# A change to a kernel

A Trainium2 kernel in raw Bass for eight cores. Each change is traced through the code before it is run; then its result is given, and at the end why.

## The inputs

From the reference program:

~~~python
kernel_name = 'mk_conv_preact_d2_conv_nchw384_r4_d43596'
_drawn_inputs = setup_inputs
def setup_inputs(seed: int=0):
    np.random.seed(seed)
    _w = jnp.asarray
    def _rec_inputs():
        import jax
        import jax.numpy as jnp
        _gk = jax.random.key(seed)
        x = -0.0001538 + 1 * jax.random.normal(jax.random.fold_in(_gk, 1), (16, 96, 32, 32), jnp.float32)
        return x
    x = _rec_inputs()
    def _L0_conv_setup():
        import jax, jax.numpy as jnp
        import numpy as np
        B, C, H, W = (16, 96, 32, 32)
        NUM_HEADS = 8
        HEAD_DIM = C // NUM_HEADS
        SCALE = HEAD_DIM ** (-0.5)
        key = jax.random.key(seed)
        k0, k1, k2, k3 = jax.random.split(key, 4)
        s = 0.02
        return {'x': jax.random.normal(k0, (B, C, H, W), dtype=jnp.float32), 'w_qkv': jax.random.normal(k1, (3 * C, C), dtype=jnp.float32) * s, 'w_proj': jax.random.normal(k2, (C, C), dtype=jnp.float32) * s, 'b_proj': jax.random.normal(k3, (C,), dtype=jnp.float32) * s}
    _L0_conv_all = _L0_conv_setup()
    _L0_conv_in = {k: v for k, v in _L0_conv_all.items() if k in ('w_qkv', 'w_proj', 'b_proj')}
    del _L0_conv_all
    def _L1_conv_setup():
        import jax, jax.numpy as jnp
        import numpy as np
        B, C, H, W = (32, 96, 28, 28)
        E, HID, K = (4, 96, 2)
        key = jax.random.key(seed)
        ks = jax.random.split(key, 5)
        x = jax.random.normal(ks[0], (B, C, H, W), jnp.float32)
        gate_w = jax.random.normal(ks[1], (C, E), jnp.float32) * 0.02
        gate_b = jnp.zeros((E,), jnp.float32)
        w1 = jax.random.normal(ks[2], (E, HID, C), jnp.float32) * 0.02
        b1 = jnp.zeros((E, HID), jnp.float32)
        w2 = jax.random.normal(ks[3], (E, C, HID), jnp.float32) * 0.02
        b2 = jnp.zeros((E, C), jnp.float32)
        return {'x': x, 'gate_w': gate_w, 'gate_b': gate_b, 'w1': w1, 'b1': b1, 'w2': w2, 'b2': b2}
    _L1_conv_all = _L1_conv_setup()
    _L1_conv_in = {k: v for k, v in _L1_conv_all.items() if k in ('gate_w', 'gate_b', 'w1', 'b1', 'w2', 'b2')}
    del _L1_conv_all
    return {'x': x, 'L0_conv_w_qkv': _L0_conv_in['w_qkv'], 'L0_conv_w_proj': _L0_conv_in['w_proj'], 'L0_conv_b_proj': _L0_conv_in['b_proj'], 'L1_conv_gate_w': _L1_conv_in['gate_w'], 'L1_conv_gate_b': _L1_conv_in['gate_b'], 'L1_conv_w1': _L1_conv_in['w1'], 'L1_conv_b1': _L1_conv_in['b1'], 'L1_conv_w2': _L1_conv_in['w2'], 'L1_conv_b2': _L1_conv_in['b2']}
def setup_inputs(seed=0):
    import zlib
    import numpy as np
    out = dict(_drawn_inputs(seed))
    spreads = {'L1_conv_gate_b': (0.0, 0.8), 'L1_conv_b1': (0.0, 0.324), 'L1_conv_b2': (0.0, 0.1)}
    factors = {'L0_conv_w_qkv': 8.0,
     'L0_conv_w_proj': 8.0,
     'L0_conv_b_proj': 3.049,
     'L1_conv_gate_w': 8.0}
    for name, (base, spread) in spreads.items():
        noise = np.random.default_rng([zlib.crc32(name.encode()), seed]).standard_normal(out[name].shape)
        drawn = base * np.exp(spread * noise) if base else spread * noise
        out[name] = jnp.asarray(drawn.astype(out[name].dtype))
    for name, factor in factors.items():
        out[name] = (out[name] * factor).astype(out[name].dtype)
    return out
~~~

## The kernel

This version passes the check below. Parts that the changes do not touch are left out, as marked.

~~~python
import struct
from contextlib import ExitStack
import concourse.bass as bass
from concourse import mybir
ALU = mybir.AluOpType
ACT = mybir.ActivationFunctionType
AX = mybir.AxisListType
F32 = mybir.dt.float32
BF16 = mybir.dt.bfloat16
I32 = mybir.dt.int32
CORES = 8
B, C, H, W = 16, 96, 32, 32
OWN = B // CORES
OTHERS = B - OWN
PASSES = OTHERS // OWN
N = H * W
NH, D = 8, 12
HG = 4
UNITS = NH // HG
GROUP = D * HG
SCALE = float(D) ** -0.5
P = 128
HALF = 512
HALVES = N // HALF
KT = N // P
QT = HALF // P
PARTS = 3
PAIRS = PARTS * PARTS * D
ROWS = PAIRS + PARTS
ONES0 = 96
VW = 32
LW = VW // UNITS
DW = NH * HALF // P
E, HID, K = 4, 96, 2
BLK = E * HID // P
SHARE = P // E
TWO_ONES = struct.unpack("f", struct.pack("I", 0x3F803F80))[0]
GRP = 3
EPS = 1e-5
LEAST = -3.0e38
DURING_SEARCH = OWN
GUESS = 0x5F3759DF
NEWTON_STEPS = 3
ROUNDS = 2 * OWN
STEPS = KT * UNITS * HALVES
ALL = OWN * STEPS
UNIT = KT
NUNITS = ALL // UNIT
HSTEPS = UNITS * KT
LEAD = 11
SLOTS = ALL + LEAD
SHARED = HG * QT
MAXIMA = tuple((u, 0, QT, UNIT * u) for u in range(NUNITS))
SC, MXB, ACC, MISC = 0, 3, 6, 7
ROT = 3
PAD_BANKS = (SC, SC + 1, SC + 2)
PIECE_BANKS = (MXB + 2, ACC, ACC, ACC)
SECOND_BANKS = (SC, SC + 1, SC + 2, ACC)
SECOND = {UNIT: (0,), UNIT + 1: (1,), UNIT + 2: (2, 3)}
FIRST_MEANS = -5
def share(t):
    return max(m for m, (_, _, _, first) in enumerate(MAXIMA) if first <= t)
def steps_end(m):
    _, _, tiles, first = MAXIMA[m]
    return first + tiles * UNIT // QT
def attended(slot):
    return slot - LEAD if slot >= LEAD else None
def searched(t):
    return SHARED + HG * (t - UNIT)
LATE = HG * (ALL - LEAD)
LATE_RING = (SC, SC + 1, SC + 2, MXB, MXB + 1, MXB + 2)
SCORE_BANKS = [SC + i % ROT for i in range(LATE)] + [
    LATE_RING[(LATE % ROT + n) % len(LATE_RING)] for n in range(HG * LEAD)]
def tile_before(i):
    before = [n for n in range(i) if SCORE_BANKS[n] == SCORE_BANKS[i]]
    if before:
        return before[-1], None
    last = [m for m in range(searched(ALL)) if MXB + m % ROT == SCORE_BANKS[i]]
    return None, last[-1] if last else None
def acc_slot(hh):
    return LEAD + HSTEPS * (hh + 1)
STATS = acc_slot(1) + 13
NORM = STATS + 2
GATE = ALL + 1
HIDDEN_SLOTS = tuple(slot for slot in range(GATE + 1, GATE + 8) if slot != acc_slot(2) + 8)
TURN = HIDDEN_SLOTS[-1] + 1
TAIL = ((None, 1, 0, 0), (SLOTS, 1, 0, 1), (SLOTS + 0.5, 1, 0, 0), (SLOTS + 1, 0, 2, 1), (SLOTS + 2, 1, 0, 1),
        (SLOTS + 3, 2, 0, 3), (SLOTS + 4, 0, 0, 0))
LAST_SHARES = (slice(0, HALF // 2), slice(HALF // 2, HALF))
Y_BANKS = (MXB, MXB + 1, MXB + 2, ACC, MXB)
REDO_NORM, REDO_COEF, REDO_TURN, REDO_COPY, REDO_HALF = range(5)
HIDDEN, RELU, SPREAD, WEIGH, MIX, ADD = range(6)
REDO = REDO_HALF + 6 * HALVES
def redo(b, what, half=None):
    return REDO * b + what if half is None else REDO * b + REDO_HALF + 6 * half + what
def misc_jobs(mixing):
    at = {}
    def put(slot, *job):
        at.setdefault(slot, []).append(job)
    for r in range(OWN):
        put(FIRST_MEANS + 2 * r, "mean", r)
        put(FIRST_MEANS + 2 * r + 1, "dev", r)
    for m in range(len(MAXIMA)):
        put(steps_end(m), "max", m)
    for i in range(2):
        put(UNIT - 2 + i, "v", 0, i)
        put(UNIT + 1 + i, "v", 1, i)
    for hh in range(OWN * HALVES - 1):
        put(acc_slot(hh) + 8, "proj", hh)
    put(NORM, "mean", OWN)
    put(NORM + 2, "dev", OWN)
    put(GATE, "gate", 0)
    if mixing:
        for i, slot in enumerate(HIDDEN_SLOTS):
            put(slot, "hidden", i)
        put(TURN, "turn", 0)
    put(SLOTS, "den")
    put(SLOTS + 0.5, "inverse den")
    put(SLOTS + 1, "proj", OWN * HALVES - 1)
    put(SLOTS + 2, "mean", OWN + 1)
    put(SLOTS + 3, "dev", OWN + 1)
    put(SLOTS + 4, "gate", 1)
    if mixing:
        put(SLOTS + 5, "turn", 1)
        for half in range(HALVES):
            put(SLOTS + 6 + half, "spread", 1, half)
    put(SLOTS + 8, "count")
    ordered = [job for slot in sorted(at) for job in at[slot]]
    return at, {job: n for n, job in enumerate(ordered)}
def wait(eng, sem, value):
    if value > 0:
        eng.wait_ge(sem, value)
def search_place(t, i):
    _, tile, tiles, first = MAXIMA[share(t)]
    h, r = divmod(HG * (t - first) + i, tiles * HALVES)
    return h, tile + r // HALVES, r % HALVES
def attention_mixture_kernel(nc, x, x_rest, wqk, wv, wp, gw, gb, w1, b1, w2, b2, b2_tiles, ident, gavg, spread_den,
                             one_row, expert_rows, out):
    with ExitStack() as ctx:
        def sb(name, shape, dt=F32):
            return ctx.enter_context(nc.sbuf_tensor(name, shape, dt))
        def fixed(name):
            return ctx.enter_context(nc.semaphore(name))
        pass_sems = []
        def sem(name):
            pass_sems.append(fixed(name))
            return pass_sems[-1]
        ps = ctx.enter_context(nc.psum_tensor("ps", [P, 8, HALF], F32))
        X = sb("X", [C, OWN, N])
        xn = sb("xn", [C, OWN, N])
        Qs = sb("Qs", [P, OWN, HALVES, UNITS, HG, HALF], BF16)
        Ks = sb("Ks", [P, OWN, UNITS, HG, N], BF16)
        V = [sb(f"V{i}", [P, KT, NH, VW]) for i in range(OWN)]
        qkf = sb("qkf", [C, 2, N])
        rest = qkf[:].rearrange("c w (i n) -> c (w i) n", n=HALF)
        parts_all = sb("parts_all", [P, 2, PARTS, N], BF16)
        parts = parts_all[0:C]
        probs = sb("probs", [P, 2, HG, HALF])
        acc_sb = [sb(f"acc_sb{i}", [P, HALF]) for i in range(HALVES)]
        den = [sb(f"den{i}", [P, HALF]) for i in range(HALVES)]
        lc = [sb(f"lc{i}", [P, DW]) for i in range(HALVES)]
        den_t = sb("den_t", [P, QT * NH])
        den_rows = sb("den_rows", [P, QT * P])
        on = [sb(f"on{i}", [P, HALF]) for i in range(HALVES)]
        q0, k1, kd = on[0], den[0], den[1]
        raise_by = probs[:].rearrange("p t h n -> p (t h) n")
        MR = HG * QT
        hm = [sb(f"hm{i}", [P, HG, QT, HALVES]) for i in range(2)]
        negm = [sb(f"negm{i}", [P, MR]) for i in range(2)]
        mts = sb("mts", [MR, P])
        mparts = sb("mparts", [MR, PARTS, P], BF16)
        identity = sb("identity", [P, P])
        gavg_sb = sb("gavg_sb", [C, C])
        wqk_sb = sb("wqk_sb", [C, 2, C])
        wv_sb = sb("wv_sb", [C, C])
        wp_sb = sb("wp_sb", [P, C])
        gw_sb = sb("gw_sb", [C, E])
        gb_sb = sb("gb_sb", [P, E])
        w1_sb = sb("w1_sb", [C, E * HID])
        b1_sb = sb("b1_sb", [P, BLK])
        w2_sb = sb("w2_sb", [P, BLK, C])
        b2_sb = sb("b2_sb", [C, E])
        b2_sum = sb("b2_sum", [C, 1])
        spread_sb = sb("spread_sb", [P, P])
        one_row_sb = sb("one_row_sb", [KT, KT, C])
        ones = sb("ones", [P, P])
        warm = sb("warm", [P, P + HALF], BF16)
        tables = sb("tables", [P, 2])
        stats = sb("stats", [C, ROUNDS, HALVES, 6])
        mv = sb("mv", [C, ROUNDS, 2])
        gm = sb("gm", [C, ROUNDS, 2])
        dev, var, sd, nt, sc, bi = (sb(n, [C, ROUNDS]) for n in ("dev", "var", "sd", "nt", "sc", "bi"))
        gl, ge, sel, found = (sb(n, [P, OWN, KT, E]) for n in ("gl", "ge", "sel", "found"))
        top = sb("top", [P, OWN, K, KT])
        wts = sb("wts", [P, OWN, K, KT])
        gt = sb("gt", [P, OWN, KT])
        scale = sb("scale", [P, OWN, KT])
        scale_t = sb("scale_t", [KT, OWN, P])
        pres = sb("pres", [P, OWN, K, E])
        flags = sb("flags", [P, K * E])
        raised = sb("raised", [P, K * E])
        least = sb("least", [P, 1])
        complete = sb("complete", [P, 1], I32)
        scale_c = qkf
        res = sb("res", [C, OWN, N])
        hdn = [m[:, 0:BLK * N].rearrange("p (k n) -> p k n", k=BLK) for m in (
            parts_all[:].rearrange("p i k n -> p (i k n)").bitcast(F32), probs[:].rearrange("p t h n -> p (t h n)"))]
        own_x = sb("own_x", [C, OWN, N])
        own_sc, own_bi = sb("own_sc", [C, OWN]), sb("own_bi", [C, OWN])
        own_wts = sb("own_wts", [P, OWN, K, KT])
        coef = [sb(f"coef{k}", [P, E, KT]) for k in range(K)]
        coef_t = sb("coef_t", [E * KT, P])
        expert_sb = sb("expert_sb", [E * KT, KT, P])
        b2_tiles_sb = sb("b2_tiles_sb", [E * KT, KT, C])
        q_dram = nc.dram_tensor("q_scratch", (OWN, HALVES, PARTS, UNITS, D, HG * HALF), BF16).ap()
        k_dram = nc.dram_tensor("k_scratch", (OWN, PARTS, UNITS, D, HG * N), BF16).ap()
        r_dram = nc.dram_tensor("r_scratch", (HALVES, NH, HALF), F32).ap()
        queue = nc.dram_tensor("queue", (OTHERS, C, N), F32).ap()
        queue_next = nc.dram_tensor("queue_next", (OTHERS - OWN, C, N), F32).ap()
        w_mean, w_qk, w_in = fixed("w_mean"), fixed("w_qk"), fixed("w_in")
        key_ones, v_zero, set_up, chain_s = fixed("key_ones"), fixed("v_zero"), fixed("set_up"), fixed("chain_s")
        warm_set, flags_ready = fixed("warm_set"), fixed("flags_ready")
        stored = fixed("stored")
        arrived = fixed("arrived")
        go = {n: fixed(f"go_{n}") for n in ("pe", "act", "dve", "pool")}
        queued, shifted = fixed("queued"), sem("shifted")
        saved, more_in, redone, stored_again = fixed("saved"), fixed("more_in"), fixed("redone"), fixed("stored_again")
        x_in = [[sem(f"x_in{b}{i}") for i in range(HALVES)] for b in range(OWN)]
        chain_v, chain_p = sem("chain_v"), sem("chain_p")
        gn_in, gn_sd, gn_out = sem("gn_in"), sem("gn_sd"), sem("gn_out")
        newton_in, newton_out = sem("newton_in"), sem("newton_out")
        xn_first, xn_ready = [sem(f"xn_first{i}") for i in range(HALVES)], sem("xn_ready")
        pad_mm, q0_ready, k1_ready, kd_ready = sem("pad_mm"), sem("q0_ready"), sem("k1_ready"), sem("kd_ready")
        differ, raised_by = sem("differ"), sem("raised_by")
        first_mm, first_hi, first_rest = sem("first_mm"), sem("first_hi"), sem("first_rest")
        first_mid, first_mid_p, first_parts = sem("first_mid"), sem("first_mid_p"), sem("first_parts")
        second_mm, second_out, parts_ready = sem("second_mm"), sem("second_out"), sem("parts_ready")
        k_out = [[sem(f"k_out{b}{k}") for k in range(PARTS)] for b in range(OWN)]
        q_out = [[sem(f"q_out{b}{i}") for i in range(HALVES)] for b in range(OWN)]
        k_in = [[sem(f"k_in{b}{g}") for g in range(UNITS)] for b in range(OWN)]
# ... lines 241 to 244 left out
        mrow_in = [sem(f"mrow_in{i}") for i in range(2)]
        st_ready, exp_done, pv_done, acc_out = sem("st_ready"), sem("exp_done"), sem("pv_done"), sem("acc_out")
        lc_in, rl_ready, r_out, l_in = sem("lc_in"), sem("rl_ready"), sem("r_out"), sem("l_in")
        den_ready, on_ready = sem("den_ready"), sem("on_ready")
# ... lines 249 to 254 left out
        PIECES = ((1, 0), (1, 1), (0, 0), (0, 1))
        K_PIECES, Q_PIECES = (0, 1), (2, 3)
        WEIGHTS = ((wv_sb, wv), (identity, ident), (wp_sb, wp), (gw_sb, gw), (w1_sb, w1), (b1_sb, b1), (w2_sb, w2),
                   (b2_sb, b2), (spread_sb, spread_den), (one_row_sb, one_row))
        W_ALL = 16 * (len(WEIGHTS) + 1)
        WEIGHTS_MORE = ((expert_sb, expert_rows), (b2_tiles_sb, b2_tiles))
        def q_stored(b, half):
            return 16 * PARTS if (b, half) == (0, 0) else 16
        def unit(u):
            b, i = divmod(u, HALVES * UNITS)
            return b, i // UNITS, i % UNITS
# ... lines 266 to 268 left out
            def store_k(b, k):
                sp.dma_start(k_dram[b, k].rearrange("g d (h n) -> (g d h) n", n=N), parts[:, 1, k]).then_inc(
                    k_out[b][k], 16)
            def store_q_part(b, half, k):
                sp.dma_start(q_dram[b, half, k].rearrange("g d (h n) -> (g d h) n", n=HALF),
                             parts[:, 0, k, half * HALF:(half + 1) * HALF]).then_inc(q_out[b][half], 16)
            def store_q(b, half):
                sp.dma_start(q_dram[b, half].rearrange("k g d (h n) -> (g d h) k n", n=HALF),
                             parts[:, 0, :, half * HALF:(half + 1) * HALF]).then_inc(q_out[b][half], 16)
            def load_k(b, g, k):
                sp.wait_ge(k_out[b][k], 16)
                sp.dma_start(Ks[k * PARTS * D:(k + 1) * PARTS * D, b, g].rearrange("p h n -> p (h n)"),
                             k_dram[b, k, g].unsqueeze(1).broadcast_to([D, PARTS, HG * N])).then_inc(k_in[b][g], 16)
            def load_q(b, half, g):
                sp.wait_ge(q_out[b][half], q_stored(b, half))
                for c in range(PARTS):
                    sp.dma_start(Qs[c * PARTS * D:(c + 1) * PARTS * D, b, half, g].rearrange("p h n -> p (h n)"),
                                 q_dram[b, half, :, g].rearrange("k d n -> d k n")).then_inc(q_in[b][half][g], 16)
# ... lines 287 to 293 left out
            def collect_den(hh):
                half = hh % HALVES
                sp.wait_ge(acc_out, hh + 1)
                sp.dma_start(lc[half][:], acc_sb[half][D:P:LW, :]).then_inc(lc_in, 16)
            def spread_den_rows(hh):
                half = hh % HALVES
                sp.wait_ge(rl_ready, hh + 1)
                sp.dma_start(r_dram[half].rearrange("h (c w) -> (h c) w", w=DW), lc[half][:]).then_inc(r_out, 16)
                sp.wait_ge(r_out, 16 * (hh + 1))
                sp.dma_start(den[half][:], r_dram[half].unsqueeze(1).broadcast_to([NH, LW, HALF])).then_inc(l_in, 16)
# ... lines 304 to 337 left out
            def store_half(half):
                sp.wait_ge(first_parts, len(PIECES))
                store_q(0, half)
            def load_half(half):
                for g in range(UNITS):
                    load_q(0, half, g)
# ... lines 344 to 359 left out
            def load_image(b, src):
                for half in range(HALVES):
                    cols = slice(half * HALF, (half + 1) * HALF)
                    sp.dma_start(X[:, b, cols], src[b, :, cols]).then_inc(x_in[b][half], 16)
# ... lines 364 to 405 left out
        def _(pe):
            def run_pass(mixing):
                jobs, number = misc_jobs(mixing)
                def turn(*job):
                    wait(pe, misc_out, number[job])
                def mean(r):
                    if r == 0:
                        pe.wait_ge(w_mean, 16)
                    pe.wait_ge(gn_in, 2 * r + 1)
                    turn("mean", r)
                    pe.matmul(ps[0:C, MISC, 0:2], gavg_sb[:], mv[:, r], start=True, stop=True).then_inc(misc_ready, 1)
                def dev_(r):
                    pe.wait_ge(gn_in, 2 * r + 2)
                    turn("dev", r)
                    pe.matmul(ps[0:C, MISC, 0:1], gavg_sb[:], dev[:, r:r + 1],
                              start=True, stop=True).then_inc(misc_ready, 1)
                def keep_warm(n, bank):
                    for _ in range(n):
                        pe.matmul(ps[:, bank, :], warm[:, 0:P], warm[:, P:], start=True, stop=True)
# ... lines 425 to 431 left out
                def project_first(i):
                    which, half = PIECES[i]
                    if i in Q_PIECES:
                        pe.wait_ge(first_rest, i)
                    pe.matmul(ps[0:C, PIECE_BANKS[i], :], wqk_sb[:, which, :], xn[:, 0, half * HALF:(half + 1) * HALF],
                              start=True, stop=True).then_inc(first_mm, 1)
                def difference(n):
                    qt, j = divmod(n, HG)
                    if n == 0:
                        pe.wait_ge(q0_ready, 1)
                        pe.wait_ge(k1_ready, 1)
                        pe.wait_ge(kd_ready, 1)
                    wait(pe, raised_by, n - ROT + 1)
                    pe.matmul(ps[:, SC + n % ROT, :], q0[VW * j:VW * j + D, qt * P:(qt + 1) * P],
                              kd[VW * j:VW * j + D, :], start=True, stop=True).then_inc(differ, 1)
                def score_half(n):
                    qt, j = divmod(n, HG)
                    if MXB + n % ROT == PIECE_BANKS[0] and n < ROT:
                        pe.wait_ge(first_rest, 1)
                    wait(pe, max_done, n - ROT + 1)
                    pe.matmul(ps[:, MXB + n % ROT, :], q0[VW * j:VW * j + D, qt * P:(qt + 1) * P],
                              k1[VW * j:VW * j + D, :], start=True, stop=True).then_inc(mx_ready, 1)
                def v(b, i):
# ... lines 455 to 458 left out
                    for k in range(n):
                        kt = i * n + k
                        mm = pe.matmul(ps[:, MISC, k * C:(k + 1) * C], xn[:, b, kt * P:(kt + 1) * P], wv_sb[:],
                                       start=True, stop=True)
                    mm.then_inc(misc_ready, 1)
                def project_second(i):
                    which, half = PIECES[i]
                    pe.wait_ge(xn_ready, 1)
                    if i == 0:
                        pe.wait_ge(raised_by, SHARED)
                        pe.wait_ge(first_rest, len(PIECES))
                    pe.matmul(ps[0:C, SECOND_BANKS[i], :], wqk_sb[:, which, :], xn[:, 1, half * HALF:(half + 1) * HALF],
                              start=True, stop=True).then_inc(second_mm, 1)
                def max_(m):
                    rows = HG * MAXIMA[m][2]
                    pe.wait_ge(negm_ready, m + 1)
                    turn("max", m)
                    pe.transpose(ps[0:rows, MISC, 0:P], negm[m % 2][:, 0:rows], identity[:]).then_inc(misc_ready, 1)
                def proj(hh):
                    if hh < OWN * HALVES - 1:
                        pe.wait_ge(on_ready, hh + 1)
                    turn("proj", hh)
                    pe.matmul(ps[0:C, MISC, :], wp_sb[:], on[hh % HALVES][:],
                              start=True, stop=True).then_inc(misc_ready, 1)
# ... lines 483 to 504 left out
                def hidden(i):
                    half, blk = divmod(i, BLK)
                    turn("hidden", i)
                    pe.matmul(ps[:, MISC, :], w1_sb[:, blk * P:(blk + 1) * P], xn[:, 0, half * HALF:(half + 1) * HALF],
                              start=True, stop=True).then_inc(misc_ready, 1)
                def turn_(b):
                    pe.wait_ge(scale_ready, b + 1)
                    turn("turn", b)
                    pe.transpose(ps[0:KT, MISC, 0:P], scale[:, b], identity[:]).then_inc(misc_ready, 1)
                def spread_to(b, half, bank):
                    for q in range(QT):
                        mm = pe.matmul(ps[0:C, bank, q * P:(q + 1) * P], one_row_sb[:, half * QT + q], scale_t[:, b],
                                       start=True, stop=True)
                    return mm
                def spread_first(half):
                    if half == 0:
                        pe.wait_ge(misc_out, number["turn", 0] + 1)
                    spread_to(0, half, SC + half).then_inc(first_spread, 1)
                def spread(b, half):
                    turn("spread", b, half)
                    spread_to(b, half, MISC).then_inc(misc_ready, 1)
                def mix(n, cols=slice(0, HALF), last=0):
                    b, half = divmod(n // BLK, HALVES)
                    blk = n % BLK
                    if b == 1:
                        pe.wait_ge(hid_out, half * BLK + blk + 1)
                    if last and blk == 0:
                        pe.wait_ge(y_out, 1)
                    mm = pe.matmul(ps[0:C, Y_BANKS[n // BLK + last], cols], w2_sb[:, blk, :],
                                   hdn[b][:, blk, half * HALF + cols.start:half * HALF + cols.stop],
                                   start=blk == 0, stop=blk == BLK - 1)
                    if blk == BLK - 1:
                        mm.then_inc(y_ready, 1)
                def count():
                    pe.wait_ge(cnt_in, OWN * K)
                    pe.wait_ge(set_up, 3)
                    turn("count")
                    for b in range(OWN):
                        mm = pe.matmul(ps[:, MISC, 0:K * E], ones[:], pres[:, b].rearrange("p k e -> p (k e)"),
                                       start=b == 0, stop=b == OWN - 1)
                    mm.then_inc(misc_ready, 1)
                does = {"mean": mean, "dev": dev_, "v": v, "max": max_, "proj": proj, "den": den_,
                        "inverse den": inverse_den, "gate": gate, "hidden": hidden, "turn": turn_, "spread": spread,
                        "count": count}
                def do_jobs(slot):
                    for job in jobs.get(slot, ()):
                        does[job[0]](*job[1:])
                def score_t(a, j):
                    m = share(a)
                    u, tile, tiles, first = MAXIMA[m]
                    b, half, g = unit(u)
                    queries = tiles * P
                    i = HG * a + j
                    if a == first and j == 0:
                        pe.wait_ge(mrow_in[m % 2], 16 * PARTS * (m // 2 + 1))
                        pe.wait_ge(k_in[b][g], 16 * PARTS)
                        pe.wait_ge(q_in[b][half][g], 16 * PARTS)
                    bank = SCORE_BANKS[i]
                    score, searched = tile_before(i)
                    if score is not None:
                        pe.wait_ge(exp_done, score + 1)
                    elif searched is not None:
                        pe.wait_ge(max_done, searched + 1)
                    for n in range(QT // tiles):
                        kt = (a - first) * (QT // tiles) + n
                        mm = pe.matmul(ps[:, bank, n * queries:(n + 1) * queries],
                                       Ks[0:ROWS, b, g, j, kt * P:(kt + 1) * P],
                                       Qs[0:ROWS, b, half, g, j, tile * P:tile * P + queries], start=True, stop=True)
                    mm.then_inc(st_ready, 1)
                def score_m(t, i):
                    u, tile, tiles, first = MAXIMA[share(t)]
                    b, half, g = unit(u)
                    h, qt, kh = search_place(t, i)
                    m = searched(t) + i
                    if t % UNIT == 0 and i == 0:
                        pe.wait_ge(k_in[b][g], 16 * PARTS)
                        pe.wait_ge(q_in[b][half][g], 16 * PARTS)
                    wait(pe, max_done, m - ROT + 1)
                    pe.matmul(ps[:, MXB + m % ROT, :], Qs[0:PAIRS, b, half, g, h, qt * P:(qt + 1) * P],
                              Ks[0:PAIRS, b, g, h, kh * HALF:(kh + 1) * HALF],
                              start=True, stop=True).then_inc(mx_ready, 1)
                def prob_v(a, part):
                    u, tile, tiles, first = MAXIMA[share(a)]
                    b, half, g = unit(u)
                    queries = tiles * P
                    several = QT // tiles
                    todo = {1: (0,), 2: (1,), 3: (2, 3)}[part] if several == QT else (0,) if part == (2 if a < LATE // HG else 3) else ()
                    if part == 1:
                        if a % STEPS == 0:
                            pe.wait_ge(misc_out, number["v", b, 1] + 1)
                        if a == 0:
                            pe.wait_ge(first_rest, len(PIECES))
                        if a % HSTEPS == 0:
                            wait(pe, acc_out, a // HSTEPS)
                    if todo:
                        pe.wait_ge(exp_done, HG * (a + 1))
                    for n in todo:
                        kt = (a - first) * several + n
                        for j in range(HG):
                            mm = pe.matmul(ps[VW * j:VW * (j + 1), ACC, tile * P:tile * P + queries],
                                           V[b][:, kt, HG * g + j, :], probs[:, a % 2, j, n * queries:(n + 1) * queries],
                                           start=a % HSTEPS == 0 and n == 0, stop=a % HSTEPS == HSTEPS - 1)
                        if n == several - 1:
                            mm.then_inc(pv_done, 1)
                for bank in PAD_BANKS:
                    keep_warm(2, bank)
                keep_warm(2, MXB)
                do_jobs(FIRST_MEANS)
                keep_warm(2, MXB)
                do_jobs(FIRST_MEANS + 1)
                keep_warm(8, MXB)
                project_pad(0, 0, 0)
                project_pad(1, 1, 1)
                do_jobs(FIRST_MEANS + 2)
                project_pad(1, 0, 2)
                do_jobs(FIRST_MEANS + 3)
                for i in K_PIECES:
                    project_first(i)
                for n in range(SHARED + 2):
                    if n == 5:
                        project_first(2)
                    if n == 10:
                        project_first(3)
                    if n == 13:
                        pe.wait_ge(w_in, W_ALL)
                        do_jobs(UNIT - 2)
                    if n < SHARED:
                        difference(n)
                    if n >= 2:
                        score_half(n - 2)
                do_jobs(UNIT - 1)
                for slot in range(UNIT, SLOTS):
                    a = attended(slot)
                    if a == 0:
                        pe.wait_ge(second_out, len(PIECES))
                    for j in range(HG):
                        if a is not None:
                            score_t(a, j)
                        if slot < ALL:
                            score_m(slot, j)
                        if a and j:
                            prob_v(a - 1, j)
                        if j == 2:
                            do_jobs(slot)
                    for i in SECOND.get(slot, ()):
                        project_second(i)
                keep_warm(3, SCORE_BANKS[HG * (ALL - 1) - 1])
                for j in range(1, HG):
                    prob_v(ALL - 1, j)
                done, spreads = 0, 0
                for slot, more, halves, idle in TAIL:
                    do_jobs(slot)
                    if mixing:
                        for n in range(done, done + more):
                            mix(n)
                        for half in range(spreads, spreads + halves):
                            spread_first(half)
                    done += more
                    spreads += halves
                    keep_warm(idle, SC + 2)
                if mixing:
                    for i in range(BLK * HALVES):
                        half, blk = divmod(i, BLK)
                        if i < HALVES:
                            pe.wait_ge(first_spread_out, i + 1)
                        wait(pe, hid_out, i - ROT + 1)
                        pe.matmul(ps[:, SC + i % ROT, :], w1_sb[:, blk * P:(blk + 1) * P],
                                  xn[:, 1, half * HALF:(half + 1) * HALF], start=True, stop=True).then_inc(hid_ready, 1)
                    do_jobs(SLOTS + 5)
                    for blk in range(BLK):
                        mix(BLK * HALVES + blk)
                        if blk < HALVES:
                            do_jobs(SLOTS + 6 + blk)
                    do_jobs(SLOTS + 8)
                    for i, cols in enumerate(LAST_SHARES):
                        for blk in range(BLK):
                            mix(BLK * (2 * HALVES - 1) + blk, cols, i)
                else:
                    do_jobs(SLOTS + 8)
            pe.wait_ge(warm_set, 2)
            run_pass(True)
            pe.wait_ge(flags_ready, 1)
            done = pe.value_load(complete[0:1, 0:1], min_val=0, max_val=1)
            with pe.If(done == 0):
                with pe.Fori(0, PASSES):
                    pe.drain().then_inc(arrived, 1)
                    pe.wait_ge(go["pe"], 1)
                    pe.sem_clear(go["pe"])
                    run_pass(False)
                pe.wait_ge(more_in, 16 * len(WEIGHTS_MORE))
                for b in range(OWN):
                    pe.wait_ge(redone, redo(b, REDO_TURN))
                    pe.transpose(ps[0:E * KT, MISC, 0:P], coef[0][:].rearrange("p e t -> p (e t)"),
                                 identity[:]).then_inc(redone, 1)
                    for half in range(HALVES):
                        cols = slice(half * HALF, (half + 1) * HALF)
                        pe.wait_ge(redone, redo(b, HIDDEN, half))
                        for blk in range(BLK):
                            mm = pe.matmul(ps[:, SC + blk, :], w1_sb[:, blk * P:(blk + 1) * P], xn[:, b, cols],
                                           start=True, stop=True)
                        mm.then_inc(redone, 1)
                        pe.wait_ge(redone, redo(b, SPREAD, half))
                        for q in range(QT):
                            mm = pe.matmul(ps[:, MXB, q * P:(q + 1) * P], expert_sb[:, half * QT + q], coef_t[:],
                                           start=True, stop=True)
                        mm.then_inc(redone, 1)
                        pe.wait_ge(redone, redo(b, MIX, half))
                        for blk in range(BLK):
                            pe.matmul(ps[0:C, MXB + 1, :], w2_sb[:, blk, :], hdn[0][:, blk, cols],
                                      start=blk == 0, stop=False)
                        for q in range(QT):
                            mm = pe.matmul(ps[0:C, MXB + 1, q * P:(q + 1) * P], b2_tiles_sb[:, half * QT + q], coef_t[:],
                                           start=False, stop=q == QT - 1)
                        mm.then_inc(redone, 1)
        @block.scalar
        def _(act):
            def run_pass(mixing):
                jobs, number = misc_jobs(mixing)
                def left(*job):
                    act.wait_ge(misc_ready, number[job] + 1)
                def deviation(r):
                    act.wait_ge(misc_out, number["dev", r] + 1)
                    nc.scalar.activation(sd[:, r:r + 1], var[:, r:r + 1], ACT.Sqrt).then_inc(gn_sd, 1)
# ... lines 728 to 737 left out
                def second_qk(i):
                    which, half = PIECES[i]
                    act.wait_ge(second_mm, i + 1)
                    act.wait_ge(first_parts, len(PIECES))
                    nc.scalar.copy(qkf[:, which, half * HALF:(half + 1) * HALF], ps[0:C, SECOND_BANKS[i], :]).then_inc(
                        second_out, 1)
                def max_(m):
                    rows = HG * MAXIMA[m][2]
                    left("max", m)
                    wait(act, mparts_ready, PARTS * m)
                    nc.scalar.copy(mts[0:rows], ps[0:rows, MISC, 0:P]).then_inc(misc_out, 1)
                def turn_(b):
                    left("turn", b)
                    nc.scalar.copy(scale_t[:, b], ps[0:KT, MISC, 0:P]).then_inc(misc_out, 1)
                def spread(b, half):
                    left("spread", b, half)
                    nc.scalar.copy(scale_c[:, b, half * HALF:(half + 1) * HALF], ps[0:C, MISC, :]).then_inc(misc_out, 1)
                does = {"v": v, "max": max_, "turn": turn_, "spread": spread}
                def do_jobs(slot):
                    for job in jobs.get(slot, ()):
                        if job[0] in does:
                            does[job[0]](*job[1:])
                def gate_exp(b):
                    act.wait_ge(e_in, 2 * b + 1)
                    nc.scalar.activation(ge[:, b], gl[:, b], ACT.Exp).then_inc(e_out, 1)
                def weight_exp(b):
                    act.wait_ge(e_in, 2 * b + 2)
                    nc.scalar.activation(gt[:, b], gt[:, b], ACT.Exp).then_inc(e_out, 1)
                def copy_acc(hh):
                    act.wait_ge(pv_done, HSTEPS * (hh + 1))
                    wait(act, on_ready, hh - 1)
                    nc.scalar.copy(acc_sb[hh % HALVES][:], ps[:, ACC, :]).then_inc(acc_out, 1)
                deviation(0)
                def first_mid_part(i):
                    which, half = PIECES[i]
                    act.wait_ge(first_rest, i + 1)
                    nc.scalar.copy(parts[:, which, 1, half * HALF:(half + 1) * HALF], rest[:, i]).then_inc(first_mid, 1)
                def first_hi_part(i):
                    which, half = PIECES[i]
                    act.wait_ge(first_mm, i + 1)
                    nc.scalar.copy(parts[:, which, 0, half * HALF:(half + 1) * HALF],
                                   ps[0:C, PIECE_BANKS[i], :]).then_inc(first_hi, 1)
                def raise_(n):
                    act.wait_ge(differ, n + 1)
                    wait(act, max_done, n - 2 * HG + 1)
                    nc.scalar.activation(raise_by[:, n % (2 * HG)], ps[:, SC + n % ROT, :], ACT.Relu).then_inc(raised_by, 1)
                act.wait_ge(gn_out, 1)
                nc.scalar.activation(xn[:, 0, HALF:N], X[:, 0, HALF:N], ACT.Identity, bias=bi[:, 0:1],
                                     scale=sc[:, 0:1]).then_inc(xn_first[1], 1)
                act.wait_ge(pad_mm, 2)
                nc.scalar.copy(k1[:], ps[:, PAD_BANKS[1], :]).then_inc(k1_ready, 1)
                deviation(1)
                first_hi_part(0)
                first_hi_part(1)
                raise_(0)
                first_mid_part(0)
                raise_(1)
                first_mid_part(1)
                for n in range(2, SHARED):
                    raise_(n)
                    if n == 4:
                        first_hi_part(2)
                    if n == 8:
                        first_hi_part(3)
                    if n == SHARED - 2:
                        do_jobs(UNIT - 2)
                act.wait_ge(gn_out, 2)
                nc.scalar.activation(xn[:, 1, :], X[:, 1, :], ACT.Identity, bias=bi[:, 1:2],
                                     scale=sc[:, 1:2]).then_inc(xn_ready, 1)
                do_jobs(UNIT - 1)
                nc.scalar.activation(tables[:, 0:1], tables[:, 0:1], ACT.Exp, scale=0.0)
                for slot in range(UNIT, SLOTS + 1):
                    a = attended(slot)
                    for j in range(HG):
                        if a is not None and a < ALL:
                            if j == 0:
                                wait(act, pv_done, a - 1)
                            if a == 0 and j == 0:
                                act.wait_ge(max_done, SHARED)
                            act.wait_ge(st_ready, HG * a + j + 1)
                            nc.scalar.activation(probs[:, a % 2, j, :], ps[:, SCORE_BANKS[HG * a + j], :], ACT.Exp,
                                                 scale=SCALE).then_inc(exp_done, 1)
                        if j == 2:
                            if a and a % HSTEPS == 0:
                                copy_acc(a // HSTEPS - 1)
                            do_jobs(slot)
                    for i in SECOND.get(slot, ()):
                        second_qk(i)
                    if slot == GATE + 1:
                        gate_exp(0)
                    if slot == GATE + 3:
                        weight_exp(0)
                if mixing:
                    for half in range(HALVES):
                        act.wait_ge(first_spread, half + 1)
                        nc.scalar.copy(scale_c[:, 0, half * HALF:(half + 1) * HALF],
                                       ps[0:C, SC + half, :]).then_inc(first_spread_out, 1)
                deviation(3)
                gate_exp(1)
                if mixing:
                    def relu(i):
                        half, blk = divmod(i, BLK)
                        act.wait_ge(hid_ready, i + 1)
                        nc.scalar.activation(hdn[1][:, blk, half * HALF:(half + 1) * HALF], ps[:, SC + i % ROT, :],
                                             ACT.Relu, bias=b1_sb[:, blk:blk + 1]).then_inc(hid_out, 1)
                    for i in range(BLK * HALVES):
                        if i == BLK:
                            weight_exp(1)
                        relu(i)
                    for slot in range(SLOTS + 5, SLOTS + 8):
                        do_jobs(slot)
                else:
                    weight_exp(1)
            nc.scalar.dma_start(gavg_sb[:], gavg).then_inc(w_mean, 16)
            nc.scalar.dma_start(wqk_sb[:], wqk).then_inc(w_qk, 16)
            act.wait_ge(warm_set, 2)
            nc.scalar.activation(tables[:, 1:2], tables[:, 0:1], ACT.Sqrt)
            run_pass(True)
            act.wait_ge(flags_ready, 1)
            done = act.value_load(complete[0:1, 0:1], min_val=0, max_val=1)
            with act.If(done == 0):
                with act.Fori(0, PASSES):
                    act.drain().then_inc(arrived, 1)
                    act.wait_ge(go["act"], 1)
                    act.sem_clear(go["act"])
                    run_pass(False)
                for b in range(OWN):
                    act.wait_ge(redone, redo(b, REDO_COPY))
                    nc.scalar.copy(coef_t[:], ps[0:E * KT, MISC, 0:P]).then_inc(redone, 1)
                    for half in range(HALVES):
                        cols = slice(half * HALF, (half + 1) * HALF)
                        act.wait_ge(redone, redo(b, RELU, half))
                        for blk in range(BLK):
                            ins = nc.scalar.activation(hdn[0][:, blk, cols], ps[:, SC + blk, :], ACT.Relu,
                                                       bias=b1_sb[:, blk:blk + 1])
                        ins.then_inc(redone, 1)
        @block.vector
        def _(dve):
            def over_e(v):
                return v.unsqueeze(2).broadcast_to([P, KT, E])
            def run_pass(mixing):
                jobs, number = misc_jobs(mixing)
                links = [0]
                def link(ins):
                    links[0] += 1
                    ins.then_inc(chain_v, 1)
                    dve.wait_ge(chain_v, links[0])
                def left(*job):
                    dve.wait_ge(misc_ready, number[job] + 1)
                def item_stats(r, half):
                    return nc.vector.bn_stats(stats[:, r, half, :], X[:, r % OWN, half * HALF:(half + 1) * HALF])
                def aggregate(r):
                    nc.vector.bn_aggr(mv[:, r], stats[:, r].rearrange("c h k -> c (h k)")).then_inc(gn_in, 1)
                def mean(r):
                    left("mean", r)
                    nc.vector.tensor_copy(gm[:, r], ps[0:C, MISC, 0:2]).then_inc(misc_out, 1)
                    dve.wait_ge(misc_out, number["mean", r] + 1)
                    link(nc.vector.tensor_tensor(dev[:, r:r + 1], mv[:, r, 0:1], gm[:, r, 0:1], ALU.subtract))
                    nc.vector.tensor_tensor(dev[:, r:r + 1], dev[:, r:r + 1], dev[:, r:r + 1], ALU.mult).then_inc(gn_in, 1)
                def dev_(r):
                    left("dev", r)
                    nc.vector.scalar_tensor_tensor(out=var[:, r:r + 1], in0=ps[0:C, MISC, 0:1], scalar=EPS,
                                                   in1=gm[:, r, 1:2], op0=ALU.add, op1=ALU.add).then_inc(misc_out, 1)
# ... lines 901 to 921 left out
                def normalise(r, half):
                    cols = slice(half * HALF, (half + 1) * HALF)
                    return nc.vector.tensor_scalar(xn[:, r % OWN, cols], X[:, r % OWN, cols], sc[:, r:r + 1],
                                                   bi[:, r:r + 1], ALU.mult, ALU.add)
                def first_rest_of(i):
                    which, half = PIECES[i]
                    dve.wait_ge(first_hi, i + 1)
                    nc.vector.tensor_tensor(rest[:, i], ps[0:C, PIECE_BANKS[i], :],
                                            parts[:, which, 0, half * HALF:(half + 1) * HALF],
                                            ALU.subtract).then_inc(first_rest, 1)
                def largest(n):
                    qt, j = divmod(n, HG)
                    dve.wait_ge(raised_by, n + 1)
                    dve.wait_ge(mx_ready, n + 1)
                    tile_ = raise_by[:, n % (2 * HG)]
                    nc.vector.tensor_tensor_reduce(out=tile_, in0=ps[:, MXB + n % ROT, :], in1=tile_, scale=1.0,
                                                   scalar=LEAST, op0=ALU.add, op1=ALU.max,
                                                   accum_out=hm[0][:, j, qt, 0:1]).then_inc(max_done, 1)
# ... lines 940 to 947 left out
                def new_stats(hh):
                    b, half = divmod(hh, HALVES)
                    link(item_stats(OWN + b, half))
                    if half == HALVES - 1:
                        aggregate(OWN + b)
                def den_():
                    left("den")
                    nc.vector.reciprocal(den_t[:], ps[:, MISC, 0:QT * NH]).then_inc(misc_out, 1)
                    dve.wait_ge(misc_out, number["den",] + 1)
                    nc.vector.tensor_copy(den_rows[:].rearrange("p (h l) -> p h l", l=LW),
                                          den_t[:].unsqueeze(2).broadcast_to([P, QT * NH, LW])).then_inc(den_ready, 1)
                def inverse_den():
                    left("inverse den")
                    nc.vector.tensor_tensor(on[1][:], acc_sb[1][:], ps[:, MISC, :], ALU.mult).then_inc(misc_out, 1)
                def hidden(i):
                    half, blk = divmod(i, BLK)
                    left("hidden", i)
                    nc.vector.tensor_scalar(hdn[0][:, blk, half * HALF:(half + 1) * HALF], ps[:, MISC, :],
                                            b1_sb[:, blk:blk + 1], 0.0, ALU.add, ALU.max).then_inc(misc_out, 1)
# ... lines 967 to 986 left out
                def gate_flags(b):
                    for k in range(K):
                        one, before_ = sel[:, b], found[:, b]
                        link(nc.vector.tensor_tensor(one, ge[:, b], over_e(top[:, b, k]), ALU.is_equal))
                        link(nc.vector.memset(before_[:, :, 0:1], 0.0))
                        for e in range(1, E):
                            link(nc.vector.tensor_tensor(before_[:, :, e], before_[:, :, e - 1], one[:, :, e - 1], ALU.max))
                        link(nc.vector.tensor_tensor(before_, before_, one, ALU.mult))
                        link(nc.vector.tensor_tensor(one, one, before_, ALU.subtract))
                        nc.vector.tensor_reduce(pres[:, b, k, :], one.rearrange("p t e -> p e t"),
                                                AX.X, ALU.max).then_inc(cnt_in, 1)
# ... lines 998 to 1001 left out
                def gate_weights(b):
                    dve.wait_ge(e_out, 2 * b + 2)
                    link(nc.vector.tensor_scalar(wts[:, b, 0], gt[:, b], 1.0, None, ALU.add))
                    link(nc.vector.reciprocal(wts[:, b, 0], wts[:, b, 0]))
                    link(nc.vector.tensor_tensor(wts[:, b, 1], wts[:, b, 0], gt[:, b], ALU.mult))
                    nc.vector.tensor_tensor(scale[:, b], wts[:, b, 0], wts[:, b, 1], ALU.add).then_inc(scale_ready, 1)
# ... lines 1008 to 1020 left out
                def count():
                    left("count")
                    nc.vector.tensor_scalar(raised[:], ps[:, MISC, 0:K * E], 0.5, None, ALU.is_gt).then_inc(misc_out, 1)
                    dve.wait_ge(misc_out, number["count",] + 1)
                does = {"mean": mean, "dev": dev_, "proj": proj, "den": den_,
                        "inverse den": inverse_den, "gate": gate, "hidden": hidden, "count": count}
                def do_jobs(slot):
                    for job in jobs.get(slot, ()):
                        if job[0] in does:
                            does[job[0]](*job[1:])
                def image_stats(b):
                    for half in range(HALVES):
                        dve.wait_ge(x_in[b][half], 16)
                        ins = item_stats(b, half)
                    link(ins)
                    aggregate(b)
# ... lines 1037 to 1060 left out
                for slot in range(UNIT, SLOTS + 1):
                    if slot < ALL:
                        m = share(slot)
                        u, tile, tiles, _ = MAXIMA[m]
# ... lines 1065 to 1122 left out
            def step(ins):
                links_out[0] += 1
                ins.then_inc(chain_s, 1)
                dve.wait_ge(chain_s, links_out[0])
# ... lines 1127 to 1131 left out
            with dve.If(done == 0):
# ... lines 1133 to 1145 left out
                for b in range(OWN):
                    wait(dve, redone, redo(b, REDO_NORM))
                    nc.vector.tensor_scalar(xn[:, b], own_x[:, b], own_sc[:, b:b + 1], own_bi[:, b:b + 1],
                                            ALU.mult, ALU.add).then_inc(redone, 1)
# ... lines 1150 to 1168 left out
                def link(ins):
                    links[0] += 1
                    ins.then_inc(chain_p, 1)
                    pool.wait_ge(chain_p, links[0])
# ... lines 1173 to 1265 left out
def kernel(x, L0_conv_w_qkv, L0_conv_w_proj, L0_conv_b_proj, L1_conv_gate_w, L1_conv_gate_b, L1_conv_w1, L1_conv_b1,
# ... lines 1267 to 1276 left out
    def hidden_order(a):
        return a.reshape(E, BLK, SHARE, -1).swapaxes(0, 1).reshape(E * HID, -1)
# ... lines 1279 to 1300 left out
    for core in range(CORES):
# ... lines 1302 to 1304 left out
    args = {n: nc.dram_tensor(f"in_{n}", a.shape, mybir.dt.from_np(a.dtype), kind="ExternalInput").ap()
            for n, a in maps[0].items()}
    out = nc.dram_tensor("out", (OWN, C, N), F32, kind="ExternalOutput").ap()
# ... lines 1308 to 1311 left out
~~~

## The check

Each version is built for the chip and then run in the instruction-level simulator with its race detector on. The run must end, and the outputs must be finite and agree with the reference within bounds. A version can fail by a data race, a semaphore race, a deadlock, NaN or inf, wrong values, a read of memory that it has not written, or a refusal by the build. The simulator fills memory that was never written with NaN and refuses most reads of bytes that still belong to an earlier tile.

## Change 1, to the kernel above

~~~diff
--- before.py
+++ after.py
@@ -53,6 +53,7 @@
 MAXIMA = tuple((u, 0, QT, UNIT * u) for u in range(NUNITS))
 SC, MXB, ACC, MISC = 0, 3, 6, 7
 ROT = 3
+PAIR = 2
 PAD_BANKS = (SC, SC + 1, SC + 2)
 PIECE_BANKS = (MXB + 2, ACC, ACC, ACC)
 SECOND_BANKS = (SC, SC + 1, SC + 2, ACC)
@@ -155,7 +156,7 @@
         rest = qkf[:].rearrange("c w (i n) -> c (w i) n", n=HALF)
         parts_all = sb("parts_all", [P, 2, PARTS, N], BF16)
         parts = parts_all[0:C]
-        probs = sb("probs", [P, 2, HG, HALF])
+        probs = sb("probs", [P, 2 * PAIR, HG, HALF])
         acc_sb = [sb(f"acc_sb{i}", [P, HALF]) for i in range(HALVES)]
         den = [sb(f"den{i}", [P, HALF]) for i in range(HALVES)]
         lc = [sb(f"lc{i}", [P, DW]) for i in range(HALVES)]
@@ -163,7 +164,7 @@
         den_rows = sb("den_rows", [P, QT * P])
         on = [sb(f"on{i}", [P, HALF]) for i in range(HALVES)]
         q0, k1, kd = on[0], den[0], den[1]
-        raise_by = probs[:].rearrange("p t h n -> p (t h) n")
+        raise_by = probs[:, 0:2].rearrange("p t h n -> p (t h) n")
         MR = HG * QT
         hm = [sb(f"hm{i}", [P, HG, QT, HALVES]) for i in range(2)]
         negm = [sb(f"negm{i}", [P, MR]) for i in range(2)]
@@ -602,7 +603,7 @@
                         kt = (a - first) * several + n
                         for j in range(HG):
                             mm = pe.matmul(ps[VW * j:VW * (j + 1), ACC, tile * P:tile * P + queries],
-                                           V[b][:, kt, HG * g + j, :], probs[:, a % 2, j, n * queries:(n + 1) * queries],
+                                           V[b][:, kt, HG * g + j, :], probs[:, a % (2 * PAIR), j, n * queries:(n + 1) * queries],
                                            start=a % HSTEPS == 0 and n == 0, stop=a % HSTEPS == HSTEPS - 1)
                         if n == several - 1:
                             mm.then_inc(pv_done, 1)
@@ -642,15 +643,18 @@
                             score_t(a, j)
                         if slot < ALL:
                             score_m(slot, j)
-                        if a and j:
-                            prob_v(a - 1, j)
+                        if a and a % PAIR == 0 and j:
+                            for before_ in range(a - PAIR, a):
+                                prob_v(before_, j)
                         if j == 2:
                             do_jobs(slot)
                     for i in SECOND.get(slot, ()):
                         project_second(i)
+                pe.wait_ge(exp_done, HG * (ALL - 1))
                 keep_warm(3, SCORE_BANKS[HG * (ALL - 1) - 1])
                 for j in range(1, HG):
-                    prob_v(ALL - 1, j)
+                    for a in range(ALL - PAIR, ALL):
+                        prob_v(a, j)
                 done, spreads = 0, 0
                 for slot, more, halves, idle in TAIL:
                     do_jobs(slot)
@@ -811,11 +815,11 @@
                     for j in range(HG):
                         if a is not None and a < ALL:
                             if j == 0:
-                                wait(act, pv_done, a - 1)
+                                wait(act, pv_done, a - 2 * PAIR + 1)
                             if a == 0 and j == 0:
                                 act.wait_ge(max_done, SHARED)
                             act.wait_ge(st_ready, HG * a + j + 1)
-                            nc.scalar.activation(probs[:, a % 2, j, :], ps[:, SCORE_BANKS[HG * a + j], :], ACT.Exp,
+                            nc.scalar.activation(probs[:, a % (2 * PAIR), j, :], ps[:, SCORE_BANKS[HG * a + j], :], ACT.Exp,
                                                  scale=SCALE).then_inc(exp_done, 1)
                         if j == 2:
                             if a and a % HSTEPS == 0:
~~~

### Trace

1. The diff, hunk by hunk.
 - `PAIR = 2` is a new constant.
 - `probs` goes from `[P, 2, HG, HALF]` to `[P, 4, HG, HALF]`, F32 in SBUF. `raise_by` becomes a view of `probs[:, 0:2]`.
 - `prob_v` reads `probs[:, a % 4, ...]`.
 - In the PE slot loop, `prob_v` runs only when `a` is even and nonzero, for steps a-2 and a-1. This touches ACC and `pv_done`.
 - `pe.wait_ge(exp_done, HG * (ALL - 1))` is added before the closing `keep_warm`, and the closing `prob_v` covers steps 62 and 63.
 - ACT's wait becomes `pv_done >= a - 3`, and its exp writes `probs[:, a % 4, j]`.

2. Constants. KT = 8, QT = 4, UNITS = 2, HALVES = 2, HG = 4, so STEPS = 32, ALL = 64, UNIT = 8, HSTEPS = 16, LEAD = 11, SLOTS = 75, SHARED = 16, LATE = 4 * 53 = 212. Every MAXIMA entry has 4 tiles, so `several` is 1, `queries` is 512, and `todo` is `(0,)` in part 2 for a < 53 and in part 3 from 53 on.

3. Does SBUF still hold everything? Bytes per partition:
 - X, xn: 16384. Qs: 32768. Ks: 32768. V: 16384. qkf: 8192. parts_all: 12288. probs: 4*4*512*4 = 32768. Running sum 151552.
 - acc_sb, den, on: 12288. lc 256, den_t 128, den_rows 2048, hm 256, negm 128, mts 512, mparts 768. Sum 167936.
 - identity 512, gavg 384, wqk 768, wv 384, wp 384, gw and gb 32, w1 1536, b1 12, w2 1152, b2 and b2_sum 20, spread 512, one_row 3072, ones 512, warm 1280, tables 8. Sum 178504.
 - The statistics, gate, weight and flag tensors with scale_t come to 2920. Sum 181424.
 - res and own_x 16384, own_sc, own_bi, own_wts and coef 400, coef_t 512, expert 4096, b2_tiles 3072. Sum 205888.
 The Trainium skill's SBUF page gives about 208 KiB usable on trn2 after the descriptor scratch. The margin is about 7000 bytes. Rounding some 80 tensors up by at most 31 bytes each costs under 2.5 KiB. It fits.

4. Views of `probs`. `raise_by` is `probs[:, 0:2]` flattened to 8 tiles of 512; `raise_` and `largest` index `n % (2 * HG)`, which is 0 to 7. The view `hdn[1]` takes the first BLK * N = 3072 elements of the flattened `probs`, now from 8192: slot 0 and half of slot 1. Both views are in bounds.

5. The rotation. The previous user of slot a % 4 is step a-4. ACT waits `pv_done >= a - 3`, and `prob_v` increments once per step in order, so that count means steps 0 to a-4 are finished.
 - a = 0..3: the value is at most 0, so `wait` emits nothing. Slots 0 and 1 held `raise_by`; `act.wait_ge(max_done, SHARED)` at a = 0 covers both its readers and writers. Slots 2 and 3 have no earlier user in the pass.
 - a = 4: waits 1. a = 17: waits 14 (step 13). a = 63: waits 60 (step 59).
 Each wait names exactly the step whose bytes are overwritten.

6. Can that wait be met? Steps a-2 and a-1 are issued in PE's iteration for even a. For exp at a = 18 the count is 15, so step 14 is needed, which PE issues at a = 16. For a = 17 step 13 is needed, issued at a = 14. For a = 63 step 59 is needed, issued at a = 60. In each case `prob_v` in PE's required iteration waits only on exps of earlier steps: at a = 16, j = 2, `exp_done >= 60` for step 14, then 64 for step 15. Exp 15 itself needs `pv_done >= 12`, issued by a = 12. No cycle appears.

7. Does PE reach those waits before score tiles needed by ACT are issued? At a = 16, j = 2, all of score_t for step 15 was issued in the previous slot, so exps up to 64 can complete. `score_t` itself waits by `tile_before` on an exp three tiles back, or six tiles back late; e.g. step 16's tile 64 waits `exp_done >= 62`. These waits are unchanged and ask only for exps already fed.

8. Is every step multiplied once? First trip: a = 2 does 0 and 1. Middle: a = 32 does 30 and 31. Last in the loop: slot 73, a = 62, does 60 and 61; a = 63 is odd and does none. The closing loop does 62 and 63. At the change of part, a = 54 does step 52 at j = 2 and step 53 at j = 3, still in order. All 64 are covered in ascending order. The loop variable `a` is rebound in the closing loop, but nothing printed after it in the pass reads it.

9. ACC and its copy. `copy_acc(0)` runs on ACT at a = 16, j = 2, waiting `pv_done >= 16`. PE issues steps 14 and 15 in part 2 of its own a = 16, and their exp demand is 64, which ACT has passed before a = 16 begins. Part 3 there has `todo` empty. Step 16, with `start=True`, is issued at a = 18 after part 1 of step 16 waits `acc_out >= 1`; `a % HSTEPS == 0` is even, so that step is first in its pair and its wait precedes both. The same holds at 32 and 48. `copy_acc(3)` at ACT's slot 75 needs 64, reached by the closing loop. No engine touches the ACC bank while the other does.

10. Other part 1 guards: `misc_out` for `v` at steps 0 and 32 and `first_rest >= 4` at step 0 are now met one slot later than before, still ahead of the matmuls that need V. Piece 3 of the second image leaves ACC by `second_out`, awaited at a = 0.

11. The closing `keep_warm(3, SCORE_BANKS[251])`. Index 251 is n = 39, ring place (2 + 39) % 6 = 5, bank MXB+2. Its last reader is exp 251, counted by `exp_done >= 252`, exactly the added wait. Tiles 252 to 255 take places 0 to 3, other banks. Without the added wait the pairing would have left that bank unguarded, since step 62's product now comes afterwards. The wait needs scores issued in the loop and `pv_done >= 59` for exp 62, both present, so it likely does not hang.

12. `relu` into `hdn[1]`: slots 0 and 1 were last read by steps 60 and 61. `relu(0)` waits `hid_ready`, incremented by a PE matmul issued after the closing `prob_v`; the skill's tensor engine page states that matmuls complete in program order, so those reads are over. In the later passes, `relu` is not run and the next pass begins after each engine's drain and `go`.

13. Jobs at MISC. `do_jobs(slot)` remains at j = 2 after `prob_v`, with the same jobs and numbering. ACT at slot 27 meets its copy before its own jobs, and PE meets the products before its jobs, so neither waits on the other in reverse. Most of the DVE slot loop and `run_pass` on other engines are left out, and `den_`, `proj` and parts of others are partly out; nothing printed there reads `probs` other than through `raise_by`.

14. Weighing. The riskiest new access is the exp's overwrite of `probs[:, a % 4]`, and `wait(act, pv_done, a - 2 * PAIR + 1)` closes it; next is the warm-up into MXB+2, closed by the added `exp_done` wait. Space fits by about 7 KB against the documented usable size, which is the main remaining risk. The values are the same products summed in the same order. The forecast is a pass.

Verdict before the run: it passes the check (chance of passing: 90 in 100).

### Result

The version passed the check. It also gave the right result on a Trainium2 chip.

## Why change 1 passed

A near version failed with a data race:

~~~text
PsumBankConflict: PSUM bank conflict (core 0): PE WRITE(ps) and the earlier Activation READ(ps) both use PSUM bank 5, partitions 0-31, and nothing orders them: the earlier instruction is Activation instruction #309 and engine PE is only synchronized with Activation instructions through #306.
Prior Instruction I-4494 : ACT Activation wait:S[st_ready]>=252 out=[dt.float32@probs_set+5632:[[8192, 128], [1, 512]]] in=[dt.float32@ps_set+2560:[[4096, 128], [1, 512]], 0, 0.28867513459481287, 0] func=ActivationFunctionType.Exp  update:S[exp_done]++1
[cut]
~~~

From that version to this one:

~~~diff
--- before.py
+++ after.py
@@ -651,4 +651,5 @@
                     for i in SECOND.get(slot, ()):
                         project_second(i)
+                pe.wait_ge(exp_done, HG * (ALL - 1))
                 keep_warm(3, SCORE_BANKS[HG * (ALL - 1) - 1])
                 for j in range(1, HG):
~~~

The place most open to breakage is `keep_warm(3, SCORE_BANKS[HG * (ALL - 1) - 1])`, where PE writes a whole PSUM bank that ACT may still be reading. `SCORE_BANKS[251]` is place (2 + 39) % 6 = 5 of `LATE_RING`, bank 5. Its last reader is the exp of step 62, j = 3, which makes `exp_done` 252.

In the kernel before the change, `prob_v(62, 3)` ran inside the loop at a = 63, and its `exp_done` wait for 252 came before `keep_warm`. Pairing moves step 62 behind `keep_warm`, where step 63 already was. The added `pe.wait_ge(exp_done, HG * (ALL - 1))` asks for 252 again.

The near version lacks only that line. Its message names the pair: PE's write of bank 5 against the exp that waited `S[st_ready]>=252` and wrote `probs_set+5632` (slot 2, j = 3, so a = 62). By the issue order, PE's reach to #306 fits exp 249, which the score of tile 255 waits for; exp 250 and the "turn" copy lie between it and #309.

The deciding rule comes from the message, and the Trainium skill's PSUM page agrees: two engines may not use one bank and quadrant at once. The near version on a chip: not run.

The `probs` slots are kept by `wait(act, pv_done, a - 2 * PAIR + 1)`, which names the step four back.

The trace in hindsight. Step 11 decided it: bank MXB+2, last reader exp 251, `exp_done` at 252, and the move of step 62's product behind the warm-up.

Step 7 is false where it says "waits by `tile_before` on an exp three tiles back, or six tiles back late". Tiles 213 to 215, the first late ones in banks 3 to 5, wait on `max_done`, and tiles 0 to 2 wait on neither. The conclusion of no cycle is unaffected.

The byte total of 205888, the `pv_done` counts and the pair order recount correctly. The pass settles the doubt about space that step 14 names. Step 13 rested on left-out DVE lines.

To carry over. When a consumer loop is regrouped so that its last trips move behind a later PSUM write, check which semaphore wait inside those trips also ordered that write against the bank's last reader, and whether the new code still makes that wait first.
